# A change to a kernel

A Trainium2 kernel in raw Bass. Each change is traced through the code before it is run; then its result is given, and at the end why.

## The inputs

From the reference program:

~~~python
kernel_name = 'mk_vit_tower_d2_tok_img1024_r4_253b91'
~~~

The reference program's inputs, by name, type and shape:

~~~text
x: float32 [16, 3, 96, 96]
L0_tok_W: float32 [256, 768]
L0_tok_b: float32 [256]
L0_tok_cls_token: float32 [1, 1, 256]
L0_tok_pos_enc: float32 [1, 37, 256]
L0_attn_Wqkv_w: float32 [256, 256]
L0_attn_Wqkv_b: float32 [256]
L0_attn_U: float32 [16, 32]
L0_attn_Wo_w: float32 [256, 256]
L0_ffn_router_w: float32 [256, 8]
L0_ffn_router_b: float32 [8]
L0_ffn_gate_w: float32 [8, 256, 688]
L0_ffn_up_w: float32 [8, 256, 688]
L0_ffn_down_w: float32 [8, 688, 256]
L0_ffn_sh_gate_w: float32 [256, 688]
L0_ffn_sh_up_w: float32 [256, 688]
L0_ffn_sh_down_w: float32 [688, 256]
L1_attn_norm1_w: float32 [256]
L1_attn_norm2_w: float32 [256]
L1_attn_g_wq: float32 [256, 256]
L1_attn_g_kv_down: float32 [256, 64]
L1_attn_g_k_up: float32 [64, 64]
L1_attn_g_v_up: float32 [64, 64]
L1_attn_g_wo: float32 [256, 256]
L1_attn_l_wq: float32 [256, 256]
L1_attn_l_wk: float32 [256, 64]
L1_attn_l_wv: float32 [256, 64]
L1_attn_l_wo: float32 [256, 256]
L1_ffn_weights: float32 [256, 256]
L1_ffn_scale: float32 [256]
L1_ffn_bias: float32 [256]
~~~

## The kernel

This version passes the check below. Parts that the changes do not touch are left out, as marked.

~~~python
from contextlib import ExitStack
import numpy as np
import concourse.bass as bass
from concourse import mybir
F32 = mybir.dt.float32
FR = mybir.dt.float32r
I32 = mybir.dt.int32
BF16 = mybir.dt.bfloat16
ALU = mybir.AluOpType
ACT = mybir.ActivationFunctionType
AX_X = mybir.AxisListType.X
P = 128
B = 16
N = 37
D = 256
DC = D // P
T = B * N
TT = -(-T // P)
TP = TT * P
HT = T // 2
PC = 6
POSK = N + 2
H = 16
DH = D // H
R = 2 * DH
BG = 4
B4 = B // BG
G4T = B4 * N
PAIRS = B // 2
HK = P // N
HG = -(-H // HK)
KR = HK * N
KV = 4
KS = 64
LAT = 64
E = 8
F = 688
FC = -(-F // P)
GP = (FC - 1) * P
CHW = 2 * DC * P
WMIX = CHW * (FC - 1)
WPART = (3 * CHW, 2 * CHW + DC * P, FC * D)
WOFF = (0, WPART[0], WPART[0] + WPART[1])
UPPER = P // 2
assert F - GP <= UPPER
WX = sum(WPART)
CAP = 256
CT = CAP // P
SU = 2 * FC
NH = SU
MAGIC = 1.5 * 2.0 ** 23
LN_EPS = 1e-5
RMS_EPS = 1e-6
NORMS = 5
BK = 512
C_ID, C_ONE, C_FOLD, C_MEAN = 0, P, 2 * P, 3 * P
C_PICK = 4 * P
EARLY = C_PICK + R
C_CSQ = EARLY
C_CSK = C_CSQ + N
C_CSG = C_CSK + T
C_CSL = C_CSG + N
C_MASK = C_CSL + N
C_HM = C_MASK + N
C_HALF = C_HM + HK
C_LT = C_HALF + 2 * TT
C_EPS = C_LT + E * E
C_TRI = C_EPS + 1
C_ROW = C_TRI + P
C_SLOT = C_ROW + TT * E
C_VALID = C_SLOT + TT * E
CW = C_VALID + TT
S_BQ = 0
S_N1 = S_BQ + H
S_N2 = S_N1 + DC
S_SC = S_N2 + DC
S_BI = S_SC + D
S_RB = S_BI + D
SW = S_RB + E
def group_rows(g):
    return min(HK, H - HK * g) * N
def rows_of(c):
    return slice(0, P) if c < FC - 1 else slice(UPPER, P)
def tower(nc, xT, tokW, sel, posb, const, iota, small, wq0, u2t, wo0, rw, wexp,
          wqg, kvd, kug, vug, wog, wql, wvl, wol, wfin, out):
    ctx = ExitStack()
    with ctx:
        def sb(name, shape, dt=F32):
            return ctx.enter_context(nc.sbuf_tensor(name, shape, dt))
        sems = {}
        def S(name):
            if name not in sems:
                sems[name] = ctx.enter_context(nc.semaphore(name))
            return sems[name]
        ps = ctx.enter_context(nc.psum_tensor("ps", [P, 8 * BK], F32))
        psb = ps[:, :].bitcast(BF16)
        def bank(i, n=1):
            return ps[:, i * BK:(i + n) * BK]
# ... lines 99 to 115 left out
        zero = sb("zero", [P, D])
        km = sb("km", [P, B, KV // 2, 2, KS])
        vo = sb("vo", [P, B, KV // 2, 2, R])
        xTh, xTl = sb("xTh", [P, DC, TP], FR), sb("xTl", [P, DC, TP], FR)
# ... lines 120 to 146 left out
        both = sb("both", [P, TT])
# ... lines 148 to 151 left out
        xg_d = nc.dram_tensor("xg_d", [E * T, D], F32, kind="Internal").ap()
        yg_d = nc.dram_tensor("yg_d", [E * CAP, D], F32, kind="Internal").ap()
        L0 = 25856
        stage0 = ExitStack()
        arena = stage0.enter_context(nc.sbuf_tensor("stage_l0", [P, L0], F32))
        stage0.close()
        expert_stage = ExitStack()
        def eb(name, shape, dt=FR):
            return expert_stage.enter_context(nc.sbuf_tensor(name, shape, dt))
# ... lines 161 to 181 left out
        VW = DH + 1
        at = {}
# ... lines 184 to 210 left out
        def ab(name, shape, dt=F32):
            return stage1.enter_context(nc.sbuf_tensor(name, shape, dt))
# ... lines 213 to 233 left out
        arena_b = ab("stage_l1b", [P, 2 * KV * 2 * 4 * N + 8 * T])
        qk = arena_a[:, 0:U5 * T].rearrange("p (u t) -> p u t", u=U5)
        sqr = arena_a[:, U5 * T:2 * U5 * T].rearrange("p (u t) -> p u t", u=U5)
        QT = 2 * 4 * N
        ex = [arena_b[:, i * KV * QT:(i + 1) * KV * QT].rearrange("p (g c) -> p g c", g=KV)
              for i in range(2)]
        oz = arena_b[:, 2 * KV * QT:2 * KV * QT + 4 * T].rearrange("p (u t) -> p u t", u=4)
        zs = arena_b[:, 2 * KV * QT + 4 * T:2 * KV * QT + 8 * T].rearrange("p (u t) -> p u t", u=4)
        stage1.close()
        VBANK = (0, 6, 2, 6)
        HALF = H // 2 * N
        OWN = 12
        def head_of(j):
            return pr.rearrange("p (t j) -> p j t", j=H)[:, j, :]
        def value_rows(b, k):
            src = bank(VBANK[b], 2)[0:KR, 0:HG * P].rearrange("p (g q r) -> p g q r", g=HG, q=BG)
            dst = vbd.rearrange("p (q b g k w) -> p b k g q w", q=BG, b=B4, g=HG, k=HK)
            return dst[0:KR, b, k, :, :, 0:DH], src[:, :, :, 0:DH], cst[0:KR, C_HM + k:C_HM + k + 1]
        HALVES = [slice(0, HT), slice(HT, TP)]
        UNITS = [(0, 0), (KV, 0), (1, 0), (2, 0), (3, 0), (KV, 1), (0, 1), (1, 1), (2, 1), (3, 1)]
        U = len(UNITS)
        KEYS = [UNITS.index((KV, hf)) for hf in range(2)]
        def unit(x, u):
            q, hf = UNITS[u]
            return x[:, q, hf * HT:(hf + 1) * HT]
        def own_keys(g, hf):
            return km[R * g:R * (g + 1), hf * B // 2:(hf + 1) * B // 2, g // 2, g % 2, 0:N]
        def folded(g, hf):
            return bank(7)[R * g:R * (g + 1), 0:HT].rearrange("p (b n) -> p b n", n=N)
        LAST = (4, 5, 6, 3, 7)
        TURN = [7] + [3] * (E - 1)
        DOWN = [(7, 0)[e % 2] for e in range(E)]
        def shared_banks(c, hf):
            gate = bank(3 + 2 * hf)[:, 0:HT]
            if c == FC - 1:
                return gate[0:UPPER], gate[UPPER:P]
            return gate, bank(4 + 2 * hf)[:, 0:HT]
        def expert_banks(g, c):
            gate = bank(4 + g % 3)[:, 0:CAP]
            if c == FC - 1:
                return gate[0:UPPER], gate[UPPER:P]
            return gate, bank(4 + g % 3)[:, CAP:2 * CAP]
# ... lines 276 to 285 left out
            def load(x, part):
                o = WOFF[part]
                sp.dma_start(raw[:, o:o + WPART[part]], wexp[x, :, o:o + WPART[part]]).then_inc(
                    S(f"d_raw{part}"), 16)
# ... lines 290 to 296 left out
            def next_load(x, part):
                sp.wait_ge(S("w_lo"), 3 * (x - 1) + part + 1)
                load(x, part)
            def store_y(e):
                sp.wait_ge(S("y_out"), e + 1)
                if e >= 1:
                    sp.wait_ge(S("d_yg"), 16 * e)
                sp.dma_start(yg_d[e * CAP:(e + 1) * CAP].rearrange("(s p) d -> p s d", p=P),
                             y32[e % 2][:, :, :]).then_inc(S("d_yg"), 16)
# ... lines 306 to 309 left out
            def load_rows(e):
                if e >= 2:
                    sp.wait_ge(S("xt_mm"), e - 1)
                sp.dma_start(xgs[e % 2][:, :, :], xg_d[e * T:e * T + CAP].rearrange(
                    "(s p) d -> p s d", p=P)).then_inc(S(f"d_xg{e % 2}"), 16)
# ... lines 315 to 349 left out
        def _(act):
            A = nc.scalar.activation
# ... lines 352 to 375 left out
            def evac_v(b):
                act.wait_ge(S("v_mm"), b + 1)
                for k in range(HK):
                    dst, src, hm = value_rows(b, k)
                    last = A(dst, src, ACT.Copy, scale=hm)
                last.then_inc(S("va"), 1)
            def evac_qf(b):
                act.wait_ge(S("qf_mm"), b + 1)
                A(qf[:, b * H * N:(b + 1) * H * N].rearrange("p (a c) -> p a c", a=2),
                  bank(4, 2).rearrange("p (a c) -> p a c", a=2)[:, :, 0:HALF], ACT.Copy).then_inc(S("qf"), 1)
# ... lines 386 to 393 left out
            def expo(p):
                act.wait_ge(S("shifted"), p + 1)
                A(pe_[p % 2], pe_[p % 2], ACT.Exp, scale=0.25).then_inc(S("expd"), 1)
            def evac_pt(p):
                act.wait_ge(S("pt_mm"), p + 1)
                if p >= 2:
                    act.wait_ge(S("y_mm"), p - 1)
                A(ptT[p % 2][0:KR, :], bank(4, 2)[0:KR, 0:HG * P], ACT.Copy).then_inc(S("pt"), 1)
# ... lines 402 to 410 left out
            def weights_hi(x, piece):
                part, n = piece // 2, WPART[piece // 2] // 2
                o = WOFF[part] + piece % 2 * n
                act.wait_ge(S(f"d_raw{part}"), 16 * x + 16)
                if x == 2 and part < 2:
                    act.wait_ge(S("gu"), (6, NH)[part])
                if x > 2 and part < 2:
                    act.wait_ge(S("gu"), NH + FC * (x - 3) + (3, FC)[part])
                if x >= 2 and part == 2:
                    act.wait_ge(S("expert_done"), x - 1)
                A(wset[x % 2][0][:, o:o + n], raw[:, o:o + n], ACT.Copy).then_inc(S("w_hi"), 1)
            for piece in range(6):
                weights_hi(1, piece)
            def evac_T(stage, scale):
                act.wait_ge(S("nT_mm"), stage)
                A(xnT[:, 0, :], bank(4, 2)[:, 0:TP], ACT.Copy if scale is None else ACT.Identity,
                  scale=1.0 if scale is None else scale).then_inc(S("nT"), 1)
# ... lines 428 to 433 left out
            def silu(i, c, n, gate):
                act.wait_ge(S("gu"), i + 1)
                A(gact[i % 2][rows_of(c), 0:n], gate[:, 0:n], ACT.Silu).then_inc(S("silu"), 1)
            def hid_hi(i, c, dst, product):
                act.wait_ge(S("hm"), i + 1)
                A(dst[rows_of(c)], product, ACT.Copy).then_inc(S("hh"), 1)
            def gathered_hi(e):
                act.wait_ge(S("xt_mm"), e + 1)
                A(xg[e % 2][0].rearrange("p k s -> p (k s)"), bank(TURN[e]), ACT.Copy).then_inc(S("xgh"), 1)
            def shared(i, c, hf):
                gate, up = shared_banks(c, hf)
                silu(i, c, HT, gate)
                hid_hi(i, c, hs[0][:, c % 2, hf * HT:(hf + 1) * HT], up)
# ... lines 447 to 452 left out
            for e in range(E):
                for c in range(FC):
# ... lines 455 to 457 left out
                    hid_hi(i, c, hr[0][:, c, :], up)
                    if c in (0, 2) and e + 2 <= E:
                        weights_hi(e + 2, c + 2)
                        weights_hi(e + 2, c + 3)
                    if c == 4 and e + 3 <= E:
                        weights_hi(e + 3, 0)
                        weights_hi(e + 3, 1)
                    if c == 3 and e + 1 < E:
                        gathered_hi(e + 1)
            act.wait_ge(S("expert_done"), E + 1)
# ... lines 468 to 479 left out
            def l1(li):
# ... lines 481 to 486 left out
                def square(u):
                    act.wait_ge(S("qkcs"), U * li + u + 1)
                    A(unit(sqr, u), unit(qk, u), ACT.Square).then_inc(S("sqr"), 1)
                def inverse_root(u):
                    act.wait_ge(S("ms_mm"), U * li + u + 1)
                    s = unit(sqr, u)
                    A(s, bank(4 + u % 3)[:, 0:HT], ACT.Ln,
                      bias=cst[:, C_EPS:C_EPS + 1]).then_inc(S("ln"), 1)
                    act.wait_ge(S("ln"), U * li + u + 1)
                    A(s, s, ACT.Exp, scale=-0.5).then_inc(S("rt"), 1)
                def take_keys(hf):
                    act.wait_ge(S("kf_mm"), 2 * li + hf + 1)
                    for g in range(2):
                        A(own_keys(g, hf), folded(g, hf), ACT.Copy).then_inc(S("kf"), 1)
# ... lines 501 to 509 left out
                def evac_o(grp):
                    for i in range(2):
                        act.wait_ge(S("o_mm"), 8 * li + 2 * grp + i + 1)
                        src = bank(4 + 2 * (grp % 2) + i)[:, 0:QT].rearrange(
                            "p (a u n) -> p a u n", a=2, u=4)
                        b = 4 * grp + 2 * i
                        dst = oz.rearrange("p u (b n) -> p b u n", b=B)[:, b:b + 2]
                        A(dst, src, ACT.Copy).then_inc(S("o"), 1)
                def inverse(grp):
                    s = zs[:, :, grp * 4 * N:(grp + 1) * 4 * N]
                    act.wait_ge(S("zs"), 4 * li + grp + 1)
                    A(s, s, ACT.Ln).then_inc(S("lnz"), 1)
                    act.wait_ge(S("lnz"), 4 * li + grp + 1)
                    A(s, s, ACT.Exp, scale=-1.0).then_inc(S("zi"), 1)
                for grp in range(6):
                    if grp < 4:
                        for g in range(KV):
                            act.wait_ge(S("s_mm"), 16 * li + 4 * grp + g + 1)
                            if grp >= 2:
                                act.wait_ge(S("o_mm"), 8 * li + 2 * (grp - 1))
                            A(ex[grp % 2][:, g, :], bank(g)[:, 0:QT], ACT.Exp,
                              scale=0.25).then_inc(S("ex"), 1)
                    if 1 <= grp <= 4:
                        evac_o(grp - 1)
# ... lines 534 to 539 left out
        def _(dve):
            V = nc.vector
            chain = [0]
            def link(ins):
                chain[0] += 1
                ins.then_inc(S("dve_chain"), 1)
                dve.wait_ge(S("dve_chain"), chain[0])
            link(V.memset(bank(6, 2), 1.0))
# ... lines 548 to 551 left out
            def ternary(w, tmp_p, tmp_n, colsum, factor):
                link(V.reduce_sum(thr[:, 0:1], colsum, AX_X))
                link(V.tensor_scalar(thr[:, 1:2], thr[:, 0:1], factor, None, ALU.mult))
                link(V.tensor_scalar(thr[:, 2:3], thr[:, 1:2], -1.0, None, ALU.mult))
                link(V.tensor_scalar(tmp_p, w, thr[:, 1:2], None, ALU.is_ge))
                link(V.tensor_scalar(tmp_n, w, thr[:, 2:3], None, ALU.is_le))
# ... lines 558 to 567 left out
            for q in range(4):
                r = slice(32 * q, 32 * q + 32)
                link(V.tensor_copy(m2[r, r], bank(7)[r, 0:R]))
            V.memset(bank(7)[:, 0:R], 1.0).then_inc(S("m2"), 1)
# ... lines 572 to 582 left out
            def tile_stats(src, t):
                V.bn_stats(stats[:, t, :], src[:, t, :]).then_inc(S("bn"), 1)
            def aggregate():
                norm_count[0] += TT
                dve.wait_ge(S("bn"), norm_count[0])
                for t in range(TT):
                    V.bn_aggr(mv[:, t, :], stats[:, t, :]).then_inc(S("bn2"), 1)
                dve.wait_ge(S("bn2"), norm_count[0])
            def moments(src):
                for t in range(TT):
                    tile_stats(src, t)
                aggregate()
            def residual(dst, wait, src):
                for t in range(TT):
                    wait(t)
                    link(V.tensor_tensor(dst[:, t, :], dst[:, t, :], src(t), ALU.add))
                    tile_stats(dst, t)
                aggregate()
            pows = [0]
            def root():
                pows[0] += 1
                dve.wait_ge(S("rstd"), pows[0])
            def layernorm(src, dst, signal=None):
                V.tensor_scalar(vtmp[:, :], mv[:, :, 1], LN_EPS, None, ALU.add).then_inc(S("var"), 1)
                root()
                for t in range(TT):
                    last = V.tensor_scalar(dst[:, t, :], src[:, t, :], mv[:, t, 0:1], rstd[:, t:t + 1],
                                           ALU.subtract, ALU.mult)
                    if signal:
                        last.then_inc(S(signal), 1)
                return last
            def rms_root(mean_square):
                V.tensor_scalar(vtmp[:, :], mean_square, RMS_EPS, None, ALU.add).then_inc(S("var"), 1)
                root()
            def rms_scale(src, dst, signal):
                for t in range(TT):
                    V.tensor_scalar(dst[:, t, :], src[:, t, :], rstd[:, t:t + 1], None,
                                    ALU.mult).then_inc(S(signal), 1)
# ... lines 621 to 644 left out
            for jb in range(6):
                heads = slice(3 * jb, min(3 * jb + 3, H))
                dve.wait_ge(S("pr_mm"), jb + 1)
                V.tensor_tensor(
# ... lines 649 to 660 left out
            def queries(b):
                V.tensor_tensor(
                    qcs.rearrange("p (b j n) -> p b j n", b=B4, j=H)[:, b],
                    pr.rearrange("p (b n j) -> p b j n", b=B4, j=H)[:, b],
                    cst[:, C_CSQ:C_CSQ + N].unsqueeze(1).to_broadcast([P, H, N]), ALU.mult).then_inc(S("qcs"), 1)
            def keys(i):
                V.tensor_tensor(
                    kcs.rearrange("p (b r) -> p b r", b=B4)[:, 2 * i:2 * i + 2],
                    pr.rearrange("p (b r) -> p b r", b=B4)[:, 2 * i:2 * i + 2],
                    cst[:, C_CSK:C_CSK + T].unsqueeze(1).to_broadcast([P, 2, T]), ALU.mult).then_inc(S("kcs"), 1)
# ... lines 671 to 723 left out
            def take_T(stage, scale=None):
                dve.wait_ge(S("nT_mm"), stage)
                if scale is None:
                    V.tensor_copy(xnT[:, 1, :], bank(6, 2)[:, 0:TP]).then_inc(S("nT"), 1)
                else:
                    V.tensor_scalar(xnT[:, 1, :], bank(6, 2)[:, 0:TP], scale, None,
                                    ALU.mult).then_inc(S("nT"), 1)
# ... lines 731 to 780 left out
            def router_probs():
                dve.wait_ge(S("lg_exp"), 1)
                link(V.reduce_sum(lmx[:, :], le[:, :, :], AX_X))
                link(V.reciprocal(lmx[:, :], lmx[:, :]))
                link(V.tensor_tensor(le[:, :, :], le[:, :, :], lmx[:, :].unsqueeze(2).to_broadcast(each),
                                     ALU.mult))
                link(V.tensor_tensor(le[:, :, :], le[:, :, :], sel_e[:, :, :], ALU.mult))
                link(V.reduce_sum(lmx[:, :], le[:, :, :], AX_X))
                link(V.tensor_scalar(lmx[:, :], lmx[:, :], 1e-20, None, ALU.add))
                link(V.reciprocal(lmx[:, :], lmx[:, :]))
                link(V.tensor_tensor(wts[:, :, :], le[:, :, :], lmx[:, :].unsqueeze(2).to_broadcast(each),
                                     ALU.mult))
            def overflow():
                link(V.scalar_tensor_tensor(wover[:, :, :].rearrange("p e t -> p t e"), slot[:, :, :], float(CAP),
                                            wts[:, :, :], ALU.is_gt, ALU.mult))
                link(V.tensor_tensor(wts[:, :, :], wts[:, :, :], wover[:, :, :].rearrange("p e t -> p t e"),
                                     ALU.subtract))
            rest = (slice(None), slice(None), slice(0, E - 1))
            each7 = [P, TT, E - 1]
            def sources():
                link(V.tensor_tensor(base[:, :, :], sel_e[:, :, :], slots0, ALU.mult))
                link(V.scalar_tensor_tensor(key[:, :, :], slot[:, :, :], float(CAP), base[:, :, :], ALU.min,
                                            ALU.add))
                dve.wait_ge(S("to"), 2)
                link(V.reduce_max(first[:, :], key[rest], AX_X))
                link(V.reduce_sum(both[:, :], key[rest], AX_X))
                link(V.scalar_tensor_tensor(both[:, :], both[:, :], 1.0, first[:, :], ALU.subtract,
                                            ALU.subtract))
                V.tensor_scalar(of_lo[:, :], both[:, :], 0.0, None, ALU.max).then_inc(S("of"), 1)
                V.tensor_scalar(of_hi[:, :], first[:, :], 1.0, None, ALU.subtract).then_inc(S("of"), 1)
            def weights_of_each():
                link(V.tensor_tensor(key[rest], key[rest], first[:, :].unsqueeze(2).to_broadcast(each7),
                                     ALU.is_equal))
                link(V.tensor_tensor(key[rest], key[rest], wts[rest], ALU.mult))
                link(V.tensor_tensor(wts[rest], wts[rest], key[rest], ALU.subtract))
                link(V.reduce_sum(whi[:, :], key[rest], AX_X))
                link(V.reduce_sum(wlo[:, :], wts[rest], AX_X))
            def one_hot(t):
                dve.wait_ge(S("d_iota"), 16)
                V.tensor_scalar(onehot[:, t, :], iota_s, slot[:, t, E - 1:E], None,
                                ALU.is_equal).then_inc(S("onehot"), 1)
            def take_turned(s):
                dve.wait_ge(S("oh_mm"), s + 1)
                V.tensor_copy(turned[:, s, :], psb[:, 6 * BK:6 * BK + TP]).then_inc(S("turned"), 1)
            def add_shared(t):
                dve.wait_ge(S("expert_done"), 1)
                V.tensor_tensor(h[:, t, :], h[:, t, :], bank(t // 2)[:, (t % 2) * D:(t % 2 + 1) * D],
                                ALU.add).then_inc(S("h_acc"), 1)
            def add_rows(which, w, t):
                m = slice(0, min(P, T - t * P))
                dve.wait_ge(S("h_acc"), TT + which * (t + 1))
                if which == 0:
                    dve.wait_ge(S("d_lo"), 16 * TT)
                else:
                    dve.wait_ge(S(f"d_hi{t}"), 16)
                V.scalar_tensor_tensor(h[m, t, :], yrow[which][m, t, :], w[m, t:t + 1], h[m, t, :],
                                       ALU.mult, ALU.add).then_inc(S("h_acc"), 1)
            def add_last(t):
                dve.wait_ge(S("h_acc"), 2 * TT + t + 1)
                dve.wait_ge(S("last_mm"), t + 1)
                V.scalar_tensor_tensor(h[:, t, :], bank(LAST[t])[:, 0:D], wts[:, t, E - 1:E], h[:, t, :],
                                       ALU.mult, ALU.add).then_inc(S("h_acc"), 1)
            def multiply(i, c, n, up):
                dve.wait_ge(S("silu"), i + 1)
                V.tensor_tensor(up, gact[i % 2][rows_of(c), 0:n], up, ALU.mult).then_inc(S("hm"), 1)
            def hid_lo(i, c, dst, hi, product):
                r = rows_of(c)
                dve.wait_ge(S("hh"), i + 1)
                V.tensor_tensor(dst[r], product, hi[r].bitcast(F32), ALU.subtract).then_inc(S("hl"), 1)
            def gathered_lo(e):
                dve.wait_ge(S("xgh"), e + 1)
                V.tensor_tensor(xg[e % 2][1].rearrange("p k s -> p (k s)"), bank(TURN[e]),
                                xg[e % 2][0].rearrange("p k s -> p (k s)").bitcast(F32),
                                ALU.subtract).then_inc(S("xgl"), 1)
            def shared(i, c, hf):
                up = shared_banks(c, hf)[1]
                multiply(i, c, HT, up)
                s = (slice(None), c % 2, slice(hf * HT, (hf + 1) * HT))
                hid_lo(i, c, hs[1][s], hs[0][s], up)
            def take_y(e):
                dve.wait_ge(S("expert_done"), e + 2)
                if e >= 2:
                    dve.wait_ge(S("d_yg"), 16 * (e - 1))
                V.tensor_copy(y32[e % 2].rearrange("p s d -> p (s d)"), bank(DOWN[e])).then_inc(S("y_out"), 1)
# ... lines 865 to 872 left out
            for e in range(E):
                for c in range(FC):
                    i = NH + FC * e + c
                    up = expert_banks(FC * e + c, c)[1]
                    multiply(i, c, CAP, up)
                    if c == 1 and e >= 1:
                        take_y(e - 1)
                    hid_lo(i, c, hr[1][:, c, :], hr[0][:, c, :], up)
                    if e == 0 and c < TT:
                        add_shared(c)
                    if c == 3 and e + 1 < E:
                        gathered_lo(e + 1)
                    if e == 2 and c < TT:
                        one_hot(c)
                    if e in (3, 4) and c == FC - 1:
                        take_turned(e - 3)
                    if e == E - 1 and c >= 3:
                        for step in (((0, 0), (0, 1), (0, 2)), ((0, 3), (0, 4), (1, 0)), ((1, 1), (1, 2)))[c - 3]:
                            add_rows(step[0], (wlo, whi)[step[0]], step[1])
# ... lines 892 to 923 left out
            def l1(li):
# ... lines 925 to 950 left out
                def rotate(u):
                    dve.wait_ge(S("qk_mm"), U * li + u + 1)
                    V.tensor_tensor(unit(qk, u).rearrange("p (b n) -> p b n", n=N),
                                    bank(u % 4)[:, 0:HT].rearrange("p (b n) -> p b n", n=N),
                                    cs.unsqueeze(1).to_broadcast([P, 8, N]), ALU.mult).then_inc(S("qkcs"), 1)
                def normalise(u):
                    dve.wait_ge(S("rt"), U * li + u + 1)
                    V.tensor_tensor(unit(qk, u), unit(qk, u), unit(sqr, u), ALU.mult).then_inc(S("qkn"), 1)
                def take_values():
                    dve.wait_ge(S("v1_mm"), li + 1)
                    for e in range(2):
                        r = slice(KS * e, KS * e + N)
                        last = V.tensor_copy(vo[r, :, :, e, 0:DH].rearrange("p b g d -> p (b g) d"),
                                             bank(3)[r, :].rearrange("p (c d) -> p c d", d=DH))
                    last.then_inc(S("vo"), 1)
                def take_keys(hf):
                    dve.wait_ge(S("kf_mm"), 2 * li + hf + 1)
                    for g in range(2, KV):
                        V.tensor_copy(own_keys(g, hf), folded(g, hf)).then_inc(S("kfd"), 1)
# ... lines 970 to 980 left out
                def mask(grp):
                    for g in range(KV):
                        dve.wait_ge(S("ex"), 16 * li + 4 * grp + g + 1)
                        x = ex[grp % 2][:, g, :].rearrange("p (c n) -> p c n", n=N)
                        V.tensor_tensor(x, x, cst[:, C_MASK:C_MASK + N].unsqueeze(1).to_broadcast([P, 8, N]),
                                        ALU.mult).then_inc(S("exm"), 1)
                def sums(grp):
                    dve.wait_ge(S("o"), 8 * li + 2 * grp + 2)
                    s = (slice(None), slice(None), slice(grp * 4 * N, (grp + 1) * 4 * N))
                    V.stream_shuffle(zs[s], oz[s], [DH + i % DH for i in range(32)]).then_inc(S("zs"), 1)
                def divide(grp):
                    s = (slice(None), slice(None), slice(grp * 4 * N, (grp + 1) * 4 * N))
                    dve.wait_ge(S("zi"), 4 * li + grp + 1)
                    V.tensor_tensor(ozp[s], oz[s], zs[s], ALU.mult).then_inc(S("on"), 1)
# ... lines 995 to 1016 left out
        def _(pool):
# ... lines 1018 to 1020 left out
            for e in range(2):
                last = nc.gpsimd.memset(vo[KS * e:KS * e + N, :, :, e, DH:R].rearrange(
                    "p b g d -> p (b g) d"), 1.0)
            last.then_inc(S("zeros"), 1)
            pool.wait_ge(S("zeros"), 1)
            nc.gpsimd.memset(km[:, :, :, :, :], 0.0).then_inc(S("zeros"), 1)
            pool.wait_ge(S("d_tables"), 16)
            def weights_lo(x, part):
                o = WOFF[part]
                w = (slice(None), slice(o, o + WPART[part]))
                pool.wait_ge(S("w_hi"), 6 * (x - 1) + 2 * part + 2)
                nc.gpsimd.tensor_tensor(wset[x % 2][1][w], raw[w], wset[x % 2][0][w].bitcast(F32),
                                        ALU.subtract).then_inc(S("w_lo"), 1)
            for n in range(NORMS):
# ... lines 1035 to 1042 left out
                if n == 0:
# ... lines 1044 to 1046 left out
                    for part in range(3):
                        pool.wait_ge(S(f"d_raw{part}"), 16)
                        w = (slice(None), slice(WOFF[part], WOFF[part] + WPART[part]))
                        nc.gpsimd.tensor_copy(wset[0][0][w], raw[w]).then_inc(S("w_hi0"), 1)
                        pool.wait_ge(S("w_hi0"), part + 1)
# ... lines 1052 to 1089 left out
        def _(pe):
            M = nc.tensor.matmul
            def keep_clock(n, b):
                for _ in range(n):
                    M(bank(b), ones, cst[:, 0:BK], start=True, stop=True)
# ... lines 1095 to 1133 left out
            for q in range(4):
                last = M(bank(6)[32 * q:32 * q + 32, 0:G4T], ones[:, 0:32], dgf[:, q * G4T:(q + 1) * G4T],
                         start=True, stop=True, skip_group_check=True)
            last.then_inc(S("mab_mm"), 1)
            pe.wait_ge(S("xqT"), 2)
            for j in range(H):
                for q in range(4):
                    for k in range(DC):
                        last = M(ps[32 * q:32 * q + 32, (j // 3) * BK + (j % 3) * G4T:(j // 3) * BK + (j % 3 + 1) * G4T],
                                 sq0[:, k, R * j:R * j + R], xqT[:, k, q * G4T:(q + 1) * G4T],
                                 start=(k == 0), stop=(k == DC - 1), skip_group_check=True)
                if j % 3 == 2 or j == H - 1:
                    last.then_inc(S("pr_mm"), 1)
# ... lines 1147 to 1149 left out
            def queries(b):
                pe.wait_ge(S("qcs"), b + 1)
                if b >= 1:
                    pe.wait_ge(S("qf"), b)
                for i in range(2):
                    o = b * H * N + i * HALF
                    last = M(bank(4 + i)[:, 0:HALF], m2[:, :], qcs[:, o:o + HALF], start=True, stop=True)
                last.then_inc(S("qf_mm"), 1)
            def value_keys(b):
                for g in range(HG):
                    last = nc.tensor.transpose(
                        ps[0:group_rows(g), VBANK[b] * BK + g * P:VBANK[b] * BK + (g + 1) * P],
                        pr[:, b * T + KR * g:b * T + KR * g + group_rows(g)], ident)
                last.then_inc(S("v_mm"), 1)
# ... lines 1164 to 1167 left out
            def scores(p):
# ... lines 1169 to 1179 left out
                for j in range(H):
                    for par in range(2):
                        b = 2 * (p % 2) + par
                        last = M(ps[64 * par:64 * par + N, (2 * (p % 2) + j // 8) * BK + (j % 8) * N:
                                    (2 * (p % 2) + j // 8) * BK + (j % 8 + 1) * N],
                                 qf[32 * q:32 * q + 32, (b * H + j) * N:(b * H + j + 1) * N],
                                 kcs[32 * q:32 * q + 32, b * T + j * N:b * T + (j + 1) * N],
                                 start=True, stop=True, skip_group_check=True)
                last.then_inc(S("sc_mm"), 1)
            def probs_T(p):
                pe.wait_ge(S("expd"), p + 1)
                if p >= 1:
                    pe.wait_ge(S("pt"), p)
                for g in range(HG):
                    last = nc.tensor.transpose(ps[0:group_rows(g), 4 * BK + g * P:4 * BK + (g + 1) * P],
                                               pe_[p % 2][:, KR * g:KR * g + group_rows(g)], ident)
                last.then_inc(S("pt_mm"), 1)
            def values(p):
                pe.wait_ge(S("pt"), p + 1)
                if p >= 2:
                    pe.wait_ge(S("y"), p - 1)
                for g in range(HG):
                    for par in range(2):
                        o = ((2 * p + par) * HG + g) * HK * VW
                        rows, width = group_rows(g), group_rows(g) // N * VW
                        y = (6 + p % 2) * BK + HK * VW * g
                        last = M(ps[64 * par:64 * par + N, y:y + width],
                                 ptT[p % 2][0:rows, g * P + 64 * par:g * P + 64 * par + N],
                                 vbd[0:rows, o:o + width], start=True, stop=True, skip_group_check=True)
                last.then_inc(S("y_mm"), 1)
            scores(0)
# ... lines 1211 to 1236 left out
            def transposes(stage):
                for t in range(TT):
                    pe.wait_ge(S("xn"), TT * (stage - 1) + t + 1)
                    for k in range(DC):
                        last = nc.tensor.transpose(ps[:, (4 + 2 * k) * BK + t * P:(4 + 2 * k) * BK + (t + 1) * P],
                                                   xn[:, t, k * P:(k + 1) * P], ident)
                last.then_inc(S("nT_mm"), 1)
# ... lines 1244 to 1247 left out
            for t in range(TT):
                for k in range(DC):
                    last = M(bank(0)[:, t * E:(t + 1) * E], xnT[:, k, t * P:(t + 1) * P], rw_s[:, k, :],
                             start=(k == 0), stop=(k == DC - 1), skip_group_check=True)
            last.then_inc(S("lg_mm"), 1)
            def split3(dst, a, b, start, stop, skip=False):
                M(dst, a[0], b[0], start=start, stop=False, skip_group_check=skip)
                M(dst, a[0], b[1], start=False, stop=False, skip_group_check=skip)
                return M(dst, a[1], b[0], start=False, stop=stop, skip_group_check=skip)
            def chunk_at(part, k, c):
                return CHW * c + (part * DC + k) * P if c < FC - 1 else WMIX + k * P
            def parts_of(c):
                return range(2 if c < FC - 1 else 1)
            def gate_up_chunk(w, part, k, c):
                o = chunk_at(part, k, c)
                return [x[:, o:o + P] for x in w]
            def shared_gate_up(i, c, hf):
                for part in parts_of(c):
                    for k in range(DC):
                        w = gate_up_chunk(wset[0], part, k, c)
                        last = split3(bank(3 + 2 * hf + part)[:, 0:HT], w,
                                      [x[:, k, hf * HT:(hf + 1) * HT] for x in (xTh, xTl)],
                                      k == 0, k == DC - 1)
                last.then_inc(S("gu"), 1)
            def shared_down(i, c):
                pe.wait_ge(S("hl"), i + 2)
                o = WOFF[2] + c * D
                w = [x[rows_of(c), o:o + D] for x in wset[0]]
                for t in range(TT):
                    last = split3(bank(t // 2)[:, (t % 2) * D:(t % 2 + 1) * D],
                                  [x[rows_of(c), c % 2, t * P:(t + 1) * P] for x in hs], w,
                                  c == 0 and t % 2 == 0, False, True)
                if c == FC - 1:
                    last.then_inc(S("expert_done"), 1)
# ... lines 1282 to 1296 left out
            def turn_one_hot(s):
                pe.wait_ge(S("onehot"), TT)
                pe.wait_ge(S("xgl"), s + 5)
                for t in range(TT):
                    last = nc.tensor.transpose(psb[:, 6 * BK + t * P:6 * BK + (t + 1) * P],
                                               onehot[:, t, s * P:(s + 1) * P], identb[:, :])
                last.then_inc(S("oh_mm"), 1)
            def gate_up(e, c):
                g = FC * e + c
                if c == 0:
                    pe.wait_ge(S("xgl"), e + 1)
                    pe.wait_ge(S("w_lo"), 3 * e + 5)
                pe.wait_ge(S("hl"), NH + g - 2 if g >= 3 else NH)
                for part in parts_of(c):
                    for k in range(DC):
                        last = split3(bank(4 + g % 3)[:, part * CAP:(part + 1) * CAP],
                                      gate_up_chunk(wset[(e + 1) % 2], part, k, c),
                                      [x[:, k, :] for x in xg[e % 2]], k == 0, k == DC - 1, True)
                last.then_inc(S("gu"), 1)
            def down(g):
                e, c = divmod(g, FC)
                if c == 0:
                    pe.wait_ge(S("w_lo"), 3 * e + 6)
# ... lines 1320 to 1325 left out
                for s in range(CT):
                    last = split3(bank(DOWN[e])[:, s * D:(s + 1) * D],
                                  [x[rows_of(c), c, s * P:(s + 1) * P] for x in hr],
                                  [v[rows_of(c), o:o + D] for v in wset[(e + 1) % 2]],
                                  c == 0 and s == 0, c == FC - 1, True)
                if c == FC - 1:
                    last.then_inc(S("expert_done"), 1)
            pe.wait_ge(S("w_lo"), 3)
            for u in range(NH):
# ... lines 1335 to 1339 left out
                if u == 1:
                    pe.wait_ge(S("sel"), 1)
                    sel2 = sel_e[:, :, :].rearrange("p t e -> p (t e)")
                    M(bank(7)[:, 0:TT * E], cst[:, C_TRI:C_TRI + P], sel2, start=True, stop=False,
                      skip_group_check=True)
                    for t in range(TT - 1):
                        last = M(bank(7)[:, (t + 1) * E:TT * E].rearrange("p (t e) -> p t e", e=E), ones,
                                 sel_e[:, t, :].unsqueeze(1).to_broadcast([P, TT - 1 - t, E]),
                                 start=False, stop=(t == TT - 2), skip_group_check=True)
                    for t in range(TT):
                        last = M(bank(7)[:, 64:64 + E], ones, sel_e[:, t, :], start=False, stop=(t == TT - 1),
                                 skip_group_check=True)
                    last.then_inc(S("pos_mm"), 1)
                if u == NH - 2:
                    turn(0)
                if u == 3:
                    pe.wait_ge(S("lg_shift"), 1)
                if u % 2 == 1 and u >= 3:
                    shared_down(u - 3, u // 2 - 1)
            shared_down(NH - 2, FC - 1)
            for g in range(FC * E):
                e, c = divmod(g, FC)
                gate_up(e, c)
                if g >= 2:
                    down(g - 2)
                if c == 2 and e + 1 < E:
                    turn(e + 1)
                if e in (3, 4) and c == 4:
                    turn_one_hot(e - 3)
            down(FC * E - 2)
            down(FC * E - 1)
            def last_rows(t, half, start, stop):
                for s in range(CT):
                    last = M(bank(LAST[t])[:, 0:D], turned[:, s, t * P:(t + 1) * P], ylast[half][:, s, :],
                             start=start and s == 0, stop=stop and s == CT - 1, skip_group_check=True)
                return last
            pe.wait_ge(S("y7h"), 1)
# ... lines 1377 to 1385 left out
            with pe.If(more > 0):
                pe.wait_ge(S("h_acc"), 4 * TT)
                with pe.Fori(0, E) as i:
                    pe.wait_ge(S("f_raw"), 16 * i + 16)
                    for u in range(SU):
# ... lines 1391 to 1395 left out
                                o = chunk_at(part, k, c)
                                last = M(bank(3 + 2 * (u % 2) + part)[:, 0:HT], raw[:, o:o + P],
                                         xnT[:, k, hf * HT:(hf + 1) * HT], start=(k == 0), stop=(k == DC - 1))
                        last.then_inc(S("f_gu"), 1)
                        if hf == 1:
                            pe.wait_ge(S("f_hid"), SU * i + u + 1)
                            for t in range(TT):
                                m = min(P, T - t * P)
                                last = M(bank(t // 2)[0:m, (t % 2) * D:(t % 2 + 1) * D],
                                         hidf[c % 2][rows_of(c), t * P:t * P + m],
                                         raw[rows_of(c), WOFF[2] + c * D:WOFF[2] + (c + 1) * D],
                                         start=(c == 0 and t % 2 == 0), stop=(c == FC - 1),
                                         skip_group_check=True)
                    last.then_inc(S("f_dn"), 1)
                    pe.wait_ge(S("f_col"), i + 1)
            def l1(li):
                w = wl1["gl"[li]]
                keep_clock((9, 4)[li], (0, 7)[li])
                transposes(li + 2)
                pe.wait_ge(S("nT"), 2 * (li + 2))
                if li == 0:
                    pe.wait_ge(S("d_l1"), 16 * 9)
                    for hf in range(2):
                        for k in range(DC):
                            last = M(bank(4 + hf)[0:LAT, 0:HT], kvd_s[:, k, :], xnT[:, k, hf * HT:(hf + 1) * HT],
                                     start=(k == 0), stop=(k == DC - 1))
                        last.then_inc(S("lat_mm"), 1)
                def project(u):
                    q, hf = UNITS[u]
                    if u >= 4:
                        pe.wait_ge(S("qkcs"), U * li + u - 3)
                    dst = bank(u % 4)[:, 0:HT]
                    if li == 0 and q == KV:
                        pe.wait_ge(S("lat"), hf + 1)
                        last = M(dst, kug_s[:, :], latT[:, hf * HT:(hf + 1) * HT], start=True, stop=True)
                    else:
                        for k in range(DC):
                            last = M(dst, w["wq"][:, k, q, :], xnT[:, k, hf * HT:(hf + 1) * HT],
                                     start=(k == 0), stop=(k == DC - 1))
                    last.then_inc(S("qk_mm"), 1)
                def mean_square(u):
                    pe.wait_ge(S("sqr"), U * li + u + 1)
                    if li == 0 and u == 0:
                        pe.wait_ge(S("lat"), 2)
                    if u >= 3:
                        pe.wait_ge(S("rt"), U * li + u - 2)
                    M(bank(4 + u % 3)[:, 0:HT], mean16, unit(sqr, u),
                      start=True, stop=True).then_inc(S("ms_mm"), 1)
                def fold_keys(hf):
                    pe.wait_ge(S("qkn"), U * li + KEYS[hf] + 1)
                    if hf == 1:
                        pe.wait_ge(S("kf"), 4 * li + 2)
                        pe.wait_ge(S("kfd"), 4 * li + 2)
                    M(bank(7)[:, 0:HT], fold, qk[:, KV, hf * HT:(hf + 1) * HT],
                      start=True, stop=True).then_inc(S("kf_mm"), 1)
                def project_values():
                    pe.wait_ge(S("qkcs"), U * li + 8)
                    for b in range(B):
                        for e in range(2):
                            dst = bank(3)[KS * e:KS * e + KS, 2 * DH * b:2 * DH * (b + 1)]
                            if li == 0:
                                last = M(dst, latT[:, b * N:b * N + KS],
                                         vug_s[:, :].rearrange("p (g e d) -> p e g d", e=2, d=DH)[:, e],
                                         start=True, stop=True, skip_group_check=True)
                            else:
                                for k in range(DC):
                                    last = M(dst, xnT[:, k, b * N:b * N + KS],
                                             wvl_s[:, k, :].rearrange("p (g e d) -> p e g d", e=2, d=DH)[:, e],
                                             start=(k == 0), stop=(k == DC - 1), skip_group_check=True)
                    last.then_inc(S("v1_mm"), 1)
                for u in range(U):
                    project(u)
                    if u >= 2:
                        mean_square(u - 2)
                    if u == 6:
                        fold_keys(0)
                project_values()
                mean_square(U - 2)
                mean_square(U - 1)
                fold_keys(1)
                def scores(grp):
                    if grp == 0:
                        pe.wait_ge(S("qkn"), U * li + U // 2)
                        pe.wait_ge(S("kf"), 4 * li + 2)
                        pe.wait_ge(S("kfd"), 4 * li + 2)
                        pe.wait_ge(S("qkcs"), U * (li + 1))
                    if grp == 2:
                        pe.wait_ge(S("qkn"), U * (li + 1))
                        pe.wait_ge(S("kf"), 4 * (li + 1))
                        pe.wait_ge(S("kfd"), 4 * (li + 1))
                    for i in range(4):
                        b = 4 * grp + i
                        if grp >= 1:
                            pe.wait_ge(S("ex"), 16 * li + 4 * (grp - 1) + i + 1)
                        if grp == 0 and i == 3:
                            pe.wait_ge(S("vo"), li + 1)
                        for g in range(KV // 2):
                            last = M(bank(i)[:, g * 4 * N:(g + 1) * 4 * N],
                                     km[:, b, g].rearrange("p e k -> p (e k)"),
                                     qk[:, 0:KV, b * N:(b + 1) * N],
                                     start=True, stop=True, skip_group_check=True)
                        last.then_inc(S("s_mm"), 1)
                def values(grp):
                    if grp == 0:
                        pe.wait_ge(S("rt"), U * (li + 1))
                    if grp >= 2:
                        pe.wait_ge(S("o"), 8 * li + 2 * (grp - 1))
                    for i in range(4):
                        b = 4 * grp + i
                        pe.wait_ge(S("exm"), 16 * li + 4 * grp + i + 1)
                        dst = bank(4 + 2 * (grp % 2) + i // 2)[:, (i % 2) * 4 * N:(i % 2 + 1) * 4 * N]
                        for g in range(KV // 2):
                            last = M(dst[2 * R * g:2 * R * (g + 1)],
                                     vo[:, b, g].rearrange("p e r -> p (e r)"),
                                     ex[grp % 2][:, i, g * 4 * N:(g + 1) * 4 * N],
                                     start=True, stop=True, skip_group_check=True)
                        if i % 2 == 1:
                            last.then_inc(S("o_mm"), 1)
                for grp in range(5):
                    if grp < 4:
                        scores(grp)
                    if grp >= 1:
                        values(grp - 1)
                for t in range(TT):
                    pe.wait_ge(S("on"), 4 * li + (min((t + 1) * P, T) - 1) // (4 * N) + 1)
                    for g in range(KV):
                        last = M(bank(t)[:, 0:D], ozp[:, g, t * P:(t + 1) * P],
                                 w["wo"][:, g, :], start=(g == 0), stop=(g == KV - 1))
                    last.then_inc(S("wo1_mm"), 1)
            l1(0)
            l1(1)
            keep_clock(3, 7)
            transposes(4)
            def bias(t):
                M(bank(t)[:, 0:D], ones[0:1, :], sml[0:1, S_BI:S_BI + D], start=True, stop=False)
            for t in range(4):
                bias(t)
            pe.wait_ge(S("nT"), 8)
            pe.wait_ge(S("wfs"), 1)
            for t in range(TT):
                if t >= 4:
                    bias(t)
                for k in range(DC):
                    last = M(bank(t)[:, 0:D], xnT[:, k, t * P:(t + 1) * P], wfs[:, k, :],
                             start=False, stop=(k == DC - 1))
                last.then_inc(S("fin_mm"), 1)
def constants():
    c = np.zeros((P, CW), np.float32)
    c[:, C_ID:C_ID + P] = np.eye(P)
    c[:, C_ONE:C_ONE + P] = 1.0
    p = np.arange(P)
    same = (p[:, None] // R) == (p[None, :] // R)
    c[:, C_FOLD:C_FOLD + P] = same & ((p[:, None] % DH) == (p[None, :] % DH))
    c[:, C_MEAN:C_MEAN + P] = np.where(same, 1.0 / DH, 0.0)
    c[:, C_PICK:C_PICK + R] = (p[:, None] % R) == np.arange(R)[None, :]
    half = DH // 2
    def rotary(base, pos):
        inv = (np.float32(1.0) / np.float32(base) ** (np.arange(half, dtype=np.float32) / np.float32(half)))
        ang = pos.astype(np.float32)[:, None] * inv.astype(np.float32)[None, :]
        cos, sin = np.cos(ang).T, np.sin(ang).T
        return np.tile(np.concatenate([cos, cos, -sin, sin]), (BG, 1))
    c[:, C_CSQ:C_CSQ + N] = rotary(10000.0, np.arange(N))
    c[:, C_CSK:C_CSK + T] = rotary(10000.0, np.arange(T) % N)
    c[:, C_CSG:C_CSG + N] = rotary(1000000.0, np.arange(N))
    c[:, C_CSL:C_CSL + N] = rotary(10000.0, np.arange(N))
    c[:, C_MASK:C_MASK + N] = (p[:, None] % 64) <= np.arange(N)[None, :]
    c[:, C_HM:C_HM + HK] = (p // N)[:, None] == np.arange(HK)[None, :]
    c[:, C_HALF:C_HALF + 2 * TT] = -0.5
    c[:, C_LT:C_LT + E * E] = np.tril(np.ones((E, E)), -1).reshape(-1)
    c[:, C_EPS] = RMS_EPS
    c[:, C_TRI:C_TRI + P] = np.triu(np.ones((P, P)), 1)
    c[:, C_ROW:C_ROW + TT * E] = np.tile(np.arange(E) * T, TT)
    c[:, C_SLOT:C_SLOT + TT * E] = np.tile(np.arange(E) * CAP, TT)
    c[:, C_VALID:C_VALID + TT] = (p[:, None] + P * np.arange(TT)[None, :]) < T
    s = np.zeros((POSK, TP), np.float32)
    for n in range(N):
        s[n, n:T:N] = 1.0
    s[N, 0:T] = 1.0
    s[N, 0:T:N] = 0.0
    s[N + 1, 0:T:N] = 1.0
    return c, s
def layout(i):
    def arr(n):
        return np.asarray(i[n])
    def chunks(w):
        return np.ascontiguousarray(w.reshape(-1, P, w.shape[1]).transpose(1, 0, 2))
    const, sel = constants()
    out = {"const": const, "sel": sel, "iota": np.tile(np.arange(1, CAP + 1, dtype=np.float32), (P, 1))}
    g = 96 // 16
    x = arr("x").reshape(B, 3, g, 16, g, 16).transpose(1, 3, 5, 0, 2, 4).reshape(PC * P, B, g * g)
    xt = np.zeros((PC * P, TP), np.float32)
    xt[:, 0:T].reshape(PC * P, B, N)[:, :, 1:] = x
    out["xT"] = chunks(xt)
    out["tokW"] = chunks(arr("L0_tok_W").T)
    out["posb"] = np.concatenate([arr("L0_tok_pos_enc")[0], arr("L0_tok_b")[None], arr("L0_tok_cls_token")[0]])
    even, odd = np.arange(0, DH, 2), np.arange(1, DH, 2)
    rows = np.concatenate([even, odd, odd, even])
    perm = np.concatenate([even, odd])
    wq = arr("L0_attn_Wqkv_w").reshape(H, DH, D)[:, rows, :]
    out["wq0"] = chunks(wq.reshape(H * R, D).T)
    bq = arr("L0_attn_Wqkv_b").reshape(H, DH)[:, rows].T
    out["u2t"] = np.concatenate([arr("L0_attn_U")] * 2).T
    wo = arr("L0_attn_Wo_w").T.reshape(H, DH, D)[:, perm, :].reshape(D, D)
    out["wo0"] = chunks(wo)
    sm = np.zeros((P, SW), np.float32)
    sm[:, S_BQ:S_BQ + H] = np.tile(bq, (BG, 1))
# ... lines 1602 to 1624 left out
    def qrot(w):
        k = w.reshape(w.shape[0], KV, -1, DH)[:, :, :, rows].transpose(0, 2, 1, 3)
        return k.reshape(w.shape[0], -1, KV * R)
    def c3(w):
        return np.ascontiguousarray(w.reshape(-1, P, w.shape[1], w.shape[2]).transpose(1, 0, 2, 3))
    def wo1(w):
        z = np.zeros((KV, R, 4, D), np.float32)
        z[:, 0:DH] = w.reshape(KV, 4, DH, D).transpose(0, 2, 1, 3)
        return z.reshape(P, 4, D)
# ... lines 1634 to 1643 left out
_NAMES = ["xT", "tokW", "sel", "posb", "const", "iota", "small", "wq0", "u2t", "wo0", "rw", "wexp",
          "wqg", "kvd", "kug", "vug", "wog", "wql", "wvl", "wol", "wfin"]
def kernel(**inputs):
# ... lines 1647 to 1651 left out
    for name in _NAMES:
        arrays[f"in_{name}"] = laid[name]
        args.append(nc.dram_tensor(f"in_{name}", laid[name].shape, F32, kind="ExternalInput").ap())
    out = nc.dram_tensor("out_0", (T, D), F32, kind="ExternalOutput").ap()
# ... lines 1656 to 1659 left out
~~~

## The check

Each version is built for the chip and then run in the instruction-level simulator with its race detector on. The run must end, and the outputs must be finite and agree with the reference within bounds. A version can fail by a data race, a semaphore race, a deadlock, NaN or inf, wrong values, a read of memory that it has not written, or a refusal by the build. The simulator fills memory that was never written with NaN and refuses most reads of bytes that still belong to an earlier tile.

## Change 1, to the kernel above

~~~diff
--- before.py
+++ after.py
@@ -1483,18 +1483,21 @@
                         pe.wait_ge(S("qkn"), U * (li + 1))
                         pe.wait_ge(S("kf"), 4 * (li + 1))
                         pe.wait_ge(S("kfd"), 4 * (li + 1))
-                    for i in range(4):
-                        b = 4 * grp + i
+                    for half in range(2):
                         if grp >= 1:
-                            pe.wait_ge(S("ex"), 16 * li + 4 * (grp - 1) + i + 1)
-                        if grp == 0 and i == 3:
+                            pe.wait_ge(S("ex"), 16 * li + 4 * (grp - 1) + 2 * half + 2)
+                        if grp == 0 and half == 1:
                             pe.wait_ge(S("vo"), li + 1)
-                        for g in range(KV // 2):
-                            last = M(bank(i)[:, g * 4 * N:(g + 1) * 4 * N],
-                                     km[:, b, g].rearrange("p e k -> p (e k)"),
-                                     qk[:, 0:KV, b * N:(b + 1) * N],
-                                     start=True, stop=True, skip_group_check=True)
-                        last.then_inc(S("s_mm"), 1)
+                        for i in range(2):
+                            b = 4 * grp + 2 * half + i
+                            for kv in range(KV):
+                                g, e = divmod(kv, 2)
+                                r = slice(R * kv, R * kv + R)
+                                ins = M(bank(2 * half + g)[KS * e:KS * e + KS, i * 4 * N:(i + 1) * 4 * N],
+                                        km[r, b, g, e, :], qk[r, 0:KV, b * N:(b + 1) * N],
+                                        start=True, stop=True, skip_group_check=True)
+                                if i == 1 and e == 1:
+                                    ins.then_inc(S("s_mm"), 1)
                 def values(grp):
                     if grp == 0:
                         pe.wait_ge(S("rt"), U * (li + 1))
@@ -1502,12 +1505,13 @@
                         pe.wait_ge(S("o"), 8 * li + 2 * (grp - 1))
                     for i in range(4):
                         b = 4 * grp + i
-                        pe.wait_ge(S("exm"), 16 * li + 4 * grp + i + 1)
+                        if i % 2 == 0:
+                            pe.wait_ge(S("exm"), 16 * li + 4 * grp + i + 2)
                         dst = bank(4 + 2 * (grp % 2) + i // 2)[:, (i % 2) * 4 * N:(i % 2 + 1) * 4 * N]
                         for g in range(KV // 2):
                             last = M(dst[2 * R * g:2 * R * (g + 1)],
                                      vo[:, b, g].rearrange("p e r -> p (e r)"),
-                                     ex[grp % 2][:, i, g * 4 * N:(g + 1) * 4 * N],
+                                     ex[grp % 2][:, i // 2 * 2 + g, i % 2 * 4 * N:(i % 2 + 1) * 4 * N],
                                      start=True, stop=True, skip_group_check=True)
                         if i % 2 == 1:
                             last.then_inc(S("o_mm"), 1)
~~~

### Trace

**Step 1. The diff in order.**
- Hunk 1, `scores(grp)`: four per-batch steps become two halves of two batches. Each full-height matmul pair becomes four matmuls with K = 32, one per `kv`. Banks 0 to 3 are now indexed by `2 * half + g`, with columns by `i`. The `ex` and `vo` waits move to the half, and `s_mm` is raised on `i == 1 and e == 1`.
- Hunk 2, `values(grp)`: the `exm` wait is taken only for even `i`, with `+ 2`. The `ex` read index becomes `[i // 2 * 2 + g, i % 2 * 4 * N : ...]`.
- No allocation changes. `arena_b`, `km`, `vo` and `qk` keep their shapes.

**Step 2. Do the K = 32 products equal the old ones?**
`km` is `[P, B, 2, 2, 64]`. It is cleared by `nc.gpsimd.memset(km[:, :, :, :, :], 0.0)`, and `own_keys` fills `km[R * g:R * (g + 1), ..., g // 2, g % 2, 0:N]`. Keys of head `kv` therefore lie only on partitions 32·kv to 32·kv+31, at `g, e = divmod(kv, 2)`.
The old matmul contracted 128 partitions with `(e k)` as 128 output rows. For output block e only the partitions of kv = 2g+e were nonzero. The new one takes exactly those: kv = 3 gives g = 1, e = 1, r = 96..127.
`km[r, b, g, e, :]` is `[32, 64]`, and `qk[r, 0:KV, b*N:(b+1)*N]` is `[32, 4, 37]`, 148 columns. The output is 64 rows by 148 columns. Only zero terms are dropped, so the values agree.

**Step 3. Is every byte that the exponential reads written?**
ACT runs `A(ex[grp % 2][:, g, :], bank(g)[:, 0:QT], ...)` with QT = 296, over all 128 partitions.
For bank 0: half 0, g = 0. Then e = 0 writes rows 0..63 and e = 1 rows 64..127; i = 0 writes columns 0..147 and i = 1 columns 148..295. The block is complete.
Bank 3 comes from half 1, g = 1, with kv = 2 and 3, and is also complete. Rows 37..63 and 101..127 come from zero columns of `km`, so they hold 0 rather than stale data. No unwritten word is read.

**Step 4. Does `start=True` for i = 1 damage i = 0?**
The PSUM page of the Trainium skill says that `first_mm` clears written-bits over the bank and the quadrants, not data. No later matmul accumulates onto i = 0's columns, since each matmul is a complete group. The data of i = 0 stays.

**Step 5. Increments of `s_mm`, by hand for li = 0, grp = 0.**
The order within half 0 is i=0 kv 0,1,2,3; i=1 kv 0,1 (inc → 1), 2,3 (inc → 2). Half 1 gives 3 and 4.
ACT waits for `16 * li + 4 * grp + g + 1`: bank 0 at 1, bank 1 at 2, bank 2 at 3, bank 3 at 4.
At value 1, the four writes of bank 0 (kv 0 and 1, i 0 and 1) are at or before the incrementing matmul. The skill's TensorE page states that MATMULs complete in program order even when row tiles overlap, so that one increment covers them. PE then writes bank 1 while ACT reads bank 0, which are different banks.
For grp 3, li = 1 the values are 29 to 32, and 16·1+4·3+g+1 runs 29 to 32. The counts match.

**Step 6. Reuse of banks by the next group.**
The wait is `16 * li + 4 * (grp - 1) + 2 * half + 2`. For grp 1 half 0 it is ex ≥ 2, so banks 0 and 1 have been read. Half 1 needs ex ≥ 4, so banks 2 and 3 have. For grp 3, li = 1: half 0 needs 16+8+2 = 26, which is bank 1 of group 2. All targets are covered.
For grp 0 the preceding users are the projections, closed by `pe.wait_ge(S("qkcs"), U * (li + 1))`, and `project_values` in bank 3, closed by `S("vo")` at half 1. Half 1 is the first to touch bank 3; half 0 touches only 0 and 1.

**Step 7. Does the earlier `vo` wait make a cycle?**
It now also holds bank 2. `take_values` needs `v1_mm`, raised before `scores`. Part of DVE's l1 order is left out. However, `mask(0)` loops over all four `g`, and under the old code its fourth already needed the score after `vo`. `take_values` therefore cannot have stood behind `mask(0)`.
For grp ≥ 2, `exp` waits for `o_mm ≥ 8li + 2(grp-1)`, from `values(grp-2)`, which PE issues before `scores(grp)`. No cycle appears.

**Step 8. Two row tiles in one bank: a PSUM conflict?**
This is new. kv 0 (partitions 0..31) and kv 1 (32..63) can run together, and both write bank `2 * half`.
The skill's PSUM page quotes a rule that different row tiles may not access one bank at once. Its measured collision, though, is stated for one bank × quadrant, and it reports different quadrants of a bank as clean for differing engines.
Listing the targets: bank 2h quadrants 0–1 take only kv 0; quadrants 2–3 only kv 1. Bank 2h+1 quadrants 0–1 take only kv 2; quadrants 2–3 only kv 3. The i = 1 writes repeat the same row tile.
No bank × quadrant therefore gets two row tiles within a group. The earlier projections and the later `wo1` matmuls are separated by the waits already named and by `exm`. Under the quoted per-bank wording some risk remains.

**Step 9. Are the operands legal?**
Row starts are 0, 32, 64, 96, and column starts 0 and 64 with M = 64. The skill allows 32-aligned tile positions. Layer 0's scores use 32-row operands `qf[32 * q:32 * q + 32, ...]` with output at `64 * par`. The 296 columns fit within a 512-word bank, and stationary and moving operands share the same start partition. This is legal on the stated rules.

**Step 10. `mask` and `values`.**
`mask` views each bank's 296 columns as `(c n)` with 8 chunks of 37. The new column order (i, u, n) still has n innermost, and rows are (e, k), so `(p % 64) <= n` holds.
`values` i = 0 waits for exm ≥ 4grp+2 (plus 16li) and reads slots 0 and 1, columns 0..147. i = 1 reads the same slots, columns 148..295, under the same wait. i = 2 waits for +4 and reads slots 2 and 3, and i = 3 likewise.
Slot `i//2*2+g`, columns `i%2`, is exactly batch 4grp+i, group g. `vo[:, b, g]` has rows by KS·e, agreeing with the score rows. `o_mm` is still raised at odd i.

**Step 11. Reuse of `ex` and of banks 0 to 3 afterwards.**
`exp` for grp 2 waits for o_mm ≥ 2, that is all of `values(0)`, the readers of `ex[0]`. `wo1` starts after `values(3)` waited for exm = 16li+16, so all four exponentials have read their banks.

**Step 12. Weighing.**
No count, index or layout fault was found. The riskiest new access is the pair of row tiles in one bank; `bank(2 * half + g)[KS * e:KS * e + KS, ...]` closes it by giving each bank × quadrant one row tile. If a fault appears, it would be a PSUM conflict there. The forecast is that the version passes.

Verdict before the run: it passes the check (chance of passing: 85 in 100).

### Result

The version passed the check. It also gave the right result on a Trainium2 chip.

## Why change 1 passed

A near version failed with a data race:

~~~text
PsumBankConflict: PSUM bank conflict (core 0): PE WRITE(ps) and the earlier PE WRITE(ps) both use PSUM bank 0, partitions 0-31, and nothing orders them: the earlier instruction is PE instruction #1878 and engine PE is only synchronized with PE instructions through #1841. PSUM collision: two Tensor Engine matmuls from different row tiles (stationary operands at SBUF partitions 0 and 64, tiling mode 32x64) write the same PSUM bank quadrant (partitions 0-63 and 0-63) without ordering. The PE array runs different row tiles of one tiling mode concurrently; on trn2 this is NRT error 1004 (PSUM_COLLISION) at 4 or more fp32 columns per matmul and silently wrong sums at 1-2 columns.
[cut]
~~~

From that version to this one (the hunks that bear on the fault; one other is left out):

~~~diff
--- before.py
+++ after.py
@@ -1484,17 +1484,19 @@
                         pe.wait_ge(S("kf"), 4 * (li + 1))
                         pe.wait_ge(S("kfd"), 4 * (li + 1))
-                    for i in range(4):
-                        b = 4 * grp + i
+                    for half in range(2):
                         if grp >= 1:
-                            pe.wait_ge(S("ex"), 16 * li + 4 * (grp - 1) + i + 1)
-                        if grp == 0 and i == 3:
+                            pe.wait_ge(S("ex"), 16 * li + 4 * (grp - 1) + 2 * half + 2)
+                        if grp == 0 and half == 1:
                             pe.wait_ge(S("vo"), li + 1)
-                        for kv in range(KV):
-                            g, e = divmod(kv, 2)
-                            r = slice(R * kv, R * kv + R)
-                            last = M(bank(i)[KS * e:KS * e + KS, g * 4 * N:(g + 1) * 4 * N],
-                                     km[r, b, g, e, :], qk[r, 0:KV, b * N:(b + 1) * N],
-                                     start=True, stop=True, skip_group_check=True)
-                        last.then_inc(S("s_mm"), 1)
+                        for i in range(2):
+                            b = 4 * grp + 2 * half + i
+                            for kv in range(KV):
+                                g, e = divmod(kv, 2)
+                                r = slice(R * kv, R * kv + R)
+                                ins = M(bank(2 * half + g)[KS * e:KS * e + KS, i * 4 * N:(i + 1) * 4 * N],
+                                        km[r, b, g, e, :], qk[r, 0:KV, b * N:(b + 1) * N],
+                                        start=True, stop=True, skip_group_check=True)
+                                if i == 1 and e == 1:
+                                    ins.then_inc(S("s_mm"), 1)
                 def values(grp):
                     if grp == 0:
~~~

The easiest place to break is two K = 32 matmuls from different row tiles writing one PSUM bank quadrant. The line that keeps it right is `bank(2 * half + g)[KS * e:KS * e + KS, i * 4 * N:(i + 1) * 4 * N]`. With `g, e = divmod(kv, 2)`, kv 0 and 1 go to bank `2 * half`, rows 0–63 and 64–127, and kv 2 and 3 to the next bank. Each bank quadrant then gets one row tile, and i = 1 repeats the same tile.

The near version wrote `bank(i)[KS * e:KS * e + KS, g * 4 * N:(g + 1) * 4 * N]`. There kv 0 and kv 2 share bank i, rows 0–63, and differ only in columns. The message fits this pair: row tiles at SBUF partitions 0 and 64, bank 0, partitions 0–63 for both, with PE synchronized only through #1841 when #1878 is the earlier writer. Disjoint columns do not help.

The deciding rule is in the message and in the PSUM page's measurement for row tiles, both per bank × quadrant. The quoted AWS sentence bars row tiles from a whole bank, which is stricter than the message. At 148 columns the message gives NRT error 1004 for the near version; no chip run of it is shown.

The trace in hindsight. The forecast was right. Step 8 decided it: it listed the targets and found one row tile per bank quadrant, the exact property that the near version lacked. Recounted: kv 0 and 1 split bank `2 * half` by rows, kv 2 and 3 split bank `2 * half + 1`. The counts also hold: 26 in step 6 and 29 to 32 in step 5.

Step 8's open doubt, "Under the quoted per-bank wording some risk remains", got no support from the simulator pass or from the right chip result; those runs show no collision here, not a general permission. Step 7 rested partly on the left-out DVE order in l1, which it said, and argued from the old fourth `ex`.

To carry over. When a full-height matmul is split into 32-row matmuls, list for each one its row tile, PSUM bank and output quadrants. Unordered matmuls from different row tiles of one tiling mode must not share a bank quadrant, even at disjoint columns.
